# A change to a kernel

A Trainium2 kernel in raw Bass. Each change is traced through the code before it is run; then its result is given, and at the end why.

## The inputs

From the reference program:

~~~python
kernel_name = 'mk_xattn_ffn_d2_seqx_r8_8f30dc'
~~~

The reference program's inputs, by name, type and shape:

~~~text
x: float32 [8, 128, 512]
ctx_4096: float32 [8, 128, 512]
mask_Bx1x4096_ff1: float32 [8, 1, 512]
mask_1x1xSxS2_ff0: float32 [1, 1, 128, 128]
L0_xattn_Wq: float32 [64, 128]
L0_xattn_bq: float32 [64]
L0_xattn_Wk: float32 [64, 128]
L0_xattn_bk: float32 [64]
L0_xattn_Wv: float32 [64, 128]
L0_xattn_bv: float32 [64]
L0_xattn_Wo: float32 [128, 64]
L0_xattn_bo: float32 [128]
L0_ffn_w_gate: float32 [1376, 512]
L0_ffn_w_up: float32 [1376, 512]
L0_ffn_w_down: float32 [512, 1376]
L1_xattn_Wq: float32 [4096, 512]
L1_xattn_Wk: float32 [1024, 512]
L1_xattn_Wv: float32 [1024, 512]
L1_xattn_Wo: float32 [512, 4096]
L1_xattn_q_norm_w: float32 [128]
L1_xattn_k_norm_w: float32 [128]
L1_ffn_w12: float32 [1024, 512]
L1_ffn_b12: float32 [1024]
L1_ffn_w3: float32 [512, 512]
L1_ffn_b3: float32 [512]
~~~

## The kernel

This version passes the check below. Parts that the changes do not touch are left out, as marked.

~~~python
from contextlib import ExitStack
import concourse.bass as bass
from concourse import mybir
F32 = mybir.dt.float32
FR = mybir.dt.float32r
ACT = mybir.ActivationFunctionType
ALU = mybir.AluOpType
AX_X = mybir.AxisListType.X
P = 128
NB = 8
D = 512
KC = D // P
TOK = NB * P
HALF = TOK // 2
EPS = 1e-5
# ... lines 16 to 20 left out
KVH, GROUP, HD = 8, 4, 128
INTER = 1376
CH0 = (INTER + P - 1) // P
CH1 = D // P
def wait(eng, sem, value):
    if isinstance(value, int) and value <= 0:
        return
    eng.wait_ge(sem, value)
def build(nc, A, out):
    with ExitStack() as ctx:
# ... lines 31 to 34 left out
        ps = ctx.enter_context(nc.psum_tensor("ps", [P, 8, 512], F32))
# ... lines 36 to 38 left out
        ident = g_("ident", [P, P])
        ones_col = g_("ones_col", [P, 1])
        neghalf = g_("neghalf", [P, NB * 4])
        stats = g_("stats", [P, NB, 6])
        meanvar = g_("meanvar", [P, NB, 2])
        vareps = g_("vareps", [P, NB])
        rstd = g_("rstd", [P, NB])
        kT_dram = nc.dram_tensor("kT_scratch", (KVH, HD, TOK), F32, kind="Internal").ap()
        v_dram = nc.dram_tensor("v_scratch", (KVH, P, NB, HD), F32, kind="Internal").ap()
        with ExitStack() as l0:
# ... lines 49 to 93 left out
            gel_hi = a_("gel_hi", [E0, 2, 512], FR)
            gel_lo = a_("gel_lo", [E0, 2, 512], FR)
            delta0 = work0[:, 0].rearrange("p a s n -> p a (s n)")[:, 0:2]
        rest = ctx.enter_context(ExitStack())
# ... lines 98 to 114 stand in the diff
        pT_hi = r_("pT_hi", [P, 2, GROUP * P], FR)
        pT_lo = r_("pT_lo", [P, 2, GROUP * P], FR)
        mask1 = r_("mask1", [P, P])
        qvar = r_("qvar", [P, 4, GROUP])
        rq = r_("rq", [P, 2, 4, GROUP])
        negmax = r_("negmax", [P, NB, GROUP])
        psum1 = r_("psum1", [P, NB, GROUP])
        rden1 = r_("rden1", [P, NB, GROUP])
        b12 = r_("b12", [P, 2, CH1])
# ... lines 124 to 138 stand in the diff
            gT_lo = t_("gT_lo", [P, 2, 512], FR)
        names = """const_in x_in kvw_in0 kvw_in1 ctxT_in ctx_in mask_in maskb_ready maskb_in0 maskb_in1 kT_written v_written
            const_ready ident_zero ident_ready col_ready wst_hi_ready wst_lo_ready kvw_hi_ready kvw_lo_ready
            factor_ready stat_step l0_rstd_ready xn_ready xh_ready xl_ready th_ready tl_ready vaug_ready
            k_done k_copied ksum_ready krstd_step knorm_ready stack_done neghi_ready stack_ready v0_done
            v0_ready v_done v_copied kT_done kT_copied
# ... lines 145 to 154 stand in the diff
        FF = [{n: sem(f"ffn{i}_{n}") for n in (
# ... lines 156 to 161 stand in the diff
        def _(sp):
            for dst, src in ((wst_stage[:], A["wst"]), (stack_col[:, 0:6], A["stack_col"]), (wv0[:], A["wv0"]),
# ... lines 164 to 167 left out
            sp.dma_start(x[:], A["x"].rearrange("b p s -> p b s")).then_inc(S["x_in"], 16)
# ... lines 169 to 200 left out
            def ffn_load(i, c, slot):
                sp.wait_ge(FF[i]["wlo_ready"], c - 1)
                sp.dma_start(ffn_stage[:, slot], A[f"ffn{i}"][bass.ds(c, 1)].rearrange("a p n -> p (a n)"))\
                  .then_inc(FF[i][f"w_in{slot}"], 16)
            ffn_load(0, 2, 0)
            sp.wait_ge(S["x0_ready"], NB)
            sp.dma_start(mask1[:], A["mask1"]).then_inc(S["att_const_in"], 16)
            sp.dma_start(b12[:], A["b12"]).then_inc(S["att_const_in"], 16)
            sp.dma_start(b3[:], A["b3"].partition_broadcast(P)).then_inc(S["att_const_in"], 16)
            sp.wait_ge(S["kT_written"], 16 * NB)
            sp.wait_ge(S["v_written"], 16 * NB)
            def att_load(g):
# ... lines 213 to 220 stand in the diff
                sp.dma_start(wo_stage[:], A["wo"][bass.ds(g, 1)].rearrange("a p h n -> p (a h) n"))\
                  .then_inc(S["wo_in"], 16)
            att_load(0)
            with sp.Fori(3, CH0 - 1, 2) as c:
# ... lines 225 to 228 left out
            sp.wait_ge(FF[0]["wlo_ready"], CH0)
            for c in range(2):
                sp.dma_start(ffn_stage[:, c], A["ffn1"][c]).then_inc(FF[1][f"w_in{c}"], 16)
# ... lines 232 to 238 stand in the diff
        def _(pool):
            V = nc.gpsimd
            V.memset(ident[:], 0.0).then_inc(S["ident_zero"], 1)
            V.memset(neghalf[:], -0.5).then_inc(S["const_ready"], 1)
# ... lines 243 to 248 left out
            V.tensor_tensor(wst_lo[:], wst_stage[:], wst_hi[:].bitcast(F32), ALU.subtract).then_inc(S["wst_lo_ready"], 1)
            pool.wait_ge(S["const_ready"], 2)
            pool.wait_ge(S["stat_step"], 17)
            V.tensor_tensor(rstd[:], vareps[:], neghalf[:, 0:NB], ALU.pow).then_inc(S["l0_rstd_ready"], 1)
# ... lines 253 to 260 left out
            V.tensor_tensor(wkv_lo[:, 0], kv_stage, wkv_hi[:, 0].bitcast(F32), ALU.subtract).then_inc(S["kvw_lo_ready"], 1)
            pool.wait_ge(S["kvw_hi_ready"], 2)
            V.tensor_tensor(wkv_lo[:, 1], kv_stage, wkv_hi[:, 1].bitcast(F32), ALU.subtract).then_inc(S["kvw_lo_ready"], 1)
            def l0_step(b, last=False):
                pool.wait_ge(S["krstd_step"], 2 * b + 1)
                V.tensor_tensor(krstd[:], kvar[:], neghalf[:, 0:KVH], ALU.pow).then_inc(S["krstd_step"], 1)
                pool.wait_ge(S["krstd_step"], 2 * b + 2)
                wait(pool, S["kT_done"], 2 * b)
# ... lines 269 to 271 left out
                    lows(b + 1)
            l0_step(0)
# ... lines 274 to 289 stand in the diff
                        ffn_low(i, c + 1, 1)
                    ffn_low(i, n - 1, 0)
# ... lines 292 to 298 stand in the diff
                V.tensor_tensor(lo[:], stage[:], hi[:].bitcast(F32), ALU.subtract).then_inc(S[f"{name}_lo_ready"], 1)
            def q_rstd(g, half):
                pool.wait_ge(S["qvar_ready"], 2 * g + half + 1)
                V.tensor_tensor(rq[:, half], qvar[:], neghalf[:].rearrange("p (a b) -> p a b", b=GROUP)[:, 0:4],
                                ALU.pow).then_inc(S["rq_ready"], 1)
            def normalise(g, b):
                pool.wait_ge(S["rden_ready"], NB * g + b + 1)
                V.tensor_tensor(prob[:, b % 4], prob[:, b % 4],
# ... lines 307 to 313 stand in the diff
                    normalise(g, b)
                low("wo", wo_lo, wo_stage, wo_hi, g)
                q_rstd(g, 1)
                if not last:
                    low("wq", wq_lo, wq_stage, wq_hi, g + 1)
# ... lines 319 to 329 stand in the diff
            def copy(o, i):
                return nc.scalar.activation(o, i, ACT.Copy)
            act.wait_ge(S["const_in"], 16 * 8)
            copy(wst_hi[:], wst_stage[:]).then_inc(S["wst_hi_ready"], 1)
            copy(mask_sel[:], mask_sel_s[:]).then_inc(S["wst_hi_ready"], 1)
            copy(wo0_hi[:], wo0_stage[:]).then_inc(S["wo0_split"], 1)
            act.wait_ge(S["ctxT_in"], 16)
            copy(ctxT_hi[:], ctxT_stage[:]).then_inc(S["th_ready"], 1)
            act.wait_ge(S["xn_ready"], 1)
            copy(xn0_hi[:], xn0[:]).then_inc(S["xh_ready"], 1)
            act.wait_ge(S["kvw_in0"], 16)
            copy(wkv_hi[:, 0], kv_stage).then_inc(S["kvw_hi_ready"], 1)
# ... lines 342 to 396 left out
            for b in range(NB):
# ... lines 398 to 400 left out
                nc.scalar.activation(gel[:, b % 2], ps[0:E0, b % 2], ACT.Gelu).then_inc(S["gelu_ready"], 1)
                act.wait_ge(S["gelu_ready"], b + 1)
# ... lines 403 to 412 stand in the diff
                wait(act, FF[i]["down_done"], NB * (c - 1))
                copy(ffn_hi[:, slot], ffn_stage[:, slot]).then_inc(FF[i]["whi_ready"], 1)
            def ffn_act(i, c, slot, prefetch):
                for half in range(2):
                    act.wait_ge(FF[i]["gu_done"], 2 * c + half + 1)
                    wait(act, FF[i]["gated_ready"], 2 * c + half - 1)
                    bias = b12[:, 0, c:c + 1] if i == 1 else 0.0
                    nc.scalar.activation(silu[:, half], ps[:, half], ACT.Silu, bias=bias)\
                      .then_inc(FF[i]["silu_ready"], 1)
                    act.wait_ge(FF[i]["gated_ready"], 2 * c + half + 1)
                    wait(act, FF[i]["down_done"], NB * (c - 1) + 4 + 4 * half)
# ... lines 424 to 456 stand in the diff
                    e = nc.scalar.activation(prob[:, b % 4, h], prob[:, b % 4, h], ACT.Exp,
                                             bias=negmax[:, b, h:h + 1], accum_out=psum1[:, b, h:h + 1])
                e.then_inc(S["exp_ready"], 1)
            def p_part(g, b):
# ... lines 461 to 514 stand in the diff
            V = nc.vector
# ... lines 516 to 518 left out
            V.tensor_tensor(stack_col[:, 6:10].rearrange("p (a b) -> p a b", b=2),
# ... lines 520 to 536 stand in the diff
                                meanvar[:, bass.ds(b, 1), 0:1].rearrange("p a s -> p (a s)"),
                                rstd[:, bass.ds(b, 1)], ALU.subtract, ALU.mult).then_inc(S["xn_ready"], 1)
# ... lines 539 to 542 left out
                wait(dve, S["stack_done"], 4 * b)
                V.tensor_scalar(mask_bias[:], mask_step[:], MASKED, None, ALU.add).then_inc(S["maskb_ready"], 1)
# ... lines 545 to 548 left out
            V.tensor_tensor(wo0_lo[:], wo0_stage[:], wo0_hi[:].bitcast(F32), ALU.subtract).then_inc(S["wo0_split"], 1)
# ... lines 550 to 608 left out
            def add0(b):
                dve.wait_ge(S["wo0_done"], b + 1)
                dve.wait_ge(S[f"maskb_in{b % 2}"], 16 * (b // 2 + 1))
                V.scalar_tensor_tensor(delta0[:, b % 2], ps[:, 2 + b % 2], bo0[:], mask_b[:, b % 2],
                                       ALU.add, ALU.mult).then_inc(S["delta0_ready"], 1)
                dve.wait_ge(S["delta0_ready"], b + 1)
                V.tensor_tensor(x[:, b], x[:, b], delta0[:, b % 2], ALU.add).then_inc(S["x0_ready"], 1)
            gel_low(0)
            for b in range(NB):
# ... lines 618 to 637 stand in the diff
                dve.wait_ge(FF[i]["silu_ready"], 2 * c + half + 1)
                bias = b12[:, 1, c:c + 1] if i == 1 else 0.0
                wait(dve, FF[i]["glo_ready"], 2 * c + half - 1)
                V.scalar_tensor_tensor(gated[:, half], ps[:, 2 + half], bias, silu[:, half], ALU.add, ALU.mult)\
                 .then_inc(FF[i]["gated_ready"], 1)
# ... lines 643 to 674 stand in the diff
                V.tensor_scalar(qvar[:], ps[:, 7, 0:16].rearrange("p (b h) -> p b h", b=4), 1.0 / HD, EPS,
                                ALU.mult, ALU.add).then_inc(S["qvar_ready"], 1)
            def soft(g, b):
                n = 8 * g + b
                dve.wait_ge(S["s_done"], n + 1)
                dve.wait_ge(S["rq_ready"], 2 * g + b // 4 + 1)
                wait(dve, S["t_done"], n - 3)
# ... lines 682 to 688 left out
            def denominators(g, b):
                n = 8 * g + b
                dve.wait_ge(S["exp_ready"], n + 1)
                V.reciprocal(rden1[:, b], psum1[:, b]).then_inc(S["rden_ready"], 1)
# ... lines 693 to 699 stand in the diff
                dve.wait_ge(S["ohi_ready"], n + 1)
                V.tensor_tensor(oT_lo[:, b % 4], ps[:, 5].rearrange("p (h n) -> p h n", h=GROUP),
                                oT_hi[:, b % 4].bitcast(F32), ALU.subtract).then_inc(S["olo_ready"], 1)
            def x_add(g, t):
                n = 8 * g + t
                dve.wait_ge(S["wo_done"], n + 1)
# ... lines 706 to 757 stand in the diff
            def three(o, w_hi, w_lo, m_hi, m_lo, start, stop):
                T.matmul(o, w_hi, m_hi, start=start, stop=False)
                T.matmul(o, w_hi, m_lo, start=False, stop=False)
                return T.matmul(o, w_lo, m_hi, start=False, stop=stop)
            def project(o, w, bank, done):
# ... lines 763 to 765 left out
                last.then_inc(S[done], 1)
            def scores(pair, q):
                wait(pe, S["sub0_ready"], pair)
# ... lines 769 to 776 left out
            def spread(pair, q, bank):
# ... lines 778 to 784 left out
                def times_v(r):
                    pe.wait_ge(S[("t0_by_act", "t0_by_dve")[r % 2]], 2 * pair + r // 2 + 1)
                    for s in range(4):
                        head, patch = 4 * (s // 2) + r, s % 2
                        last = T.matmul(pv[:, patch, head], pT0[:, r, s], v_aug[:, 2 * q + patch, head],
                                        start=True, stop=True)
                    return last
# ... lines 792 to 863 left out
            for b in range(NB):
                if b + 1 < NB:
                    turn_o(b + 1)
                pe.wait_ge(S["gello_ready"], b + 1)
# ... lines 868 to 881 stand in the diff
                    for k in range(KC):
                        cols = slice(u * D + k * P, u * D + (k + 1) * P)
# ... lines 884 to 890 stand in the diff
                    wait(pe, FF[i]["x_added"], NB * c + t - 3)
                    toks = slice((t % 4) * P, (t % 4 + 1) * P)
# ... lines 893 to 916 stand in the diff
                if h == 0:
                    wait(pe, S["qvar_ready"], 2 * g + half)
                for b in range(4):
                    last = T.matmul(ps[:, 7, 4 * b + h:4 * b + h + 1], q_sq[:, h, b * P:(b + 1) * P], ones_col[:],
                                    start=True, stop=True)
                last.then_inc(S["ss_done"], 1)
# ... lines 923 to 943 stand in the diff
                if b == 0:
                    pe.wait_ge(S["v_lo_ready"], g + 1)
                pe.wait_ge(S["ptlo_ready"], n + 1)
                wait(pe, S["olo_ready"], n)
                three(ps[:, 5], v_hi[:, b], v_lo[:, b], pT_hi[:, b % 2], pT_lo[:, b % 2], True, True)\
                    .then_inc(S["pv_done"], 1)
            def output(g, t, after_output=False):
                n = 8 * g + t
                if t == 0:
# ... lines 953 to 959 stand in the diff
                    last = three(ps[:, t % 2], oT_hi[:, t % 4, h], oT_lo[:, t % 4, h], wo_hi[:, h], wo_lo[:, h],
                                 h == 0, h == GROUP - 1)
                last.then_inc(S["wo_done"], 1)
# ... lines 963 to 981 stand in the diff
                    if j >= 1:
                        square_sums(g, 1, j - 1)
# ... lines 984 to 1024 stand in the diff
    import concourse.bacc as _bacc
# ... lines 1026 to 1049 left out
    def ffn(gate, up, down):
        n = -(-gate.shape[0] // P)
        o = np.zeros((n, P, 3 * D), np.float32)
        for u, w in enumerate((gate, up)):
            full = np.zeros((n * P, D), np.float32)
            full[:w.shape[0]] = w
            o[:, :, u * D:(u + 1) * D] = full.reshape(n, P, KC, P).transpose(0, 3, 2, 1).reshape(n, P, D)
        full = np.zeros((n * P, D), np.float32)
        full[:down.shape[1]] = down.T
        o[:, :, 2 * D:] = full.reshape(n, P, D)
        return o
# ... lines 1061 to 1095 left out
~~~

## The check

Each version is built for the chip and then run in the instruction-level simulator with its race detector on. The run must end, and the outputs must be finite and agree with the reference within bounds. A version can fail by a data race, a semaphore race, a deadlock, NaN or inf, wrong values, a read of memory that it has not written, or a refusal by the build. The simulator fills memory that was never written with NaN and refuses most reads of bytes that still belong to an earlier tile.

## Change 1, to the kernel above

~~~diff
--- before.py
+++ after.py
@@ -98,17 +98,15 @@
         r_ = alloc(rest)
         hT_hi = r_("hT_hi", [P, KC, TOK], FR)
         hT_lo = r_("hT_lo", [P, KC, TOK], FR)
-        xn = r_("xn", [P, 2, D])
+        xn = r_("xn", [P, 4, D])
         wq_stage = r_("wq_stage", [P, GROUP, KC, P])
         wo_stage = r_("wo_stage", [P, GROUP, D])
-        kT_stage = r_("kT_stage", [P, TOK])
+        kT = r_("kT", [P, TOK])
         v_stage = r_("v_stage", [P, NB, HD])
         wq_hi = r_("wq_hi", [P, GROUP, KC, P], FR)
         wq_lo = r_("wq_lo", [P, GROUP, KC, P], FR)
         wo_hi = r_("wo_hi", [P, GROUP, D], FR)
         wo_lo = r_("wo_lo", [P, GROUP, D], FR)
-        kT_hi = r_("kT_hi", [P, TOK], FR)
-        kT_lo = r_("kT_lo", [P, TOK], FR)
         v_hi = r_("v_hi", [P, NB, HD], FR)
         v_lo = r_("v_lo", [P, NB, HD], FR)
         prob = r_("prob", [P, 4, GROUP, P])
@@ -124,15 +122,14 @@
         b3 = r_("b3", [P, D])
         with ExitStack() as att:
             t_ = alloc(att)
-            qT_hi = t_("qT_hi", [P, GROUP, HALF], FR)
-            qT_lo = t_("qT_lo", [P, GROUP, HALF], FR)
+            qT = t_("qT", [P, GROUP, HALF])
             q_sq = t_("q_sq", [P, GROUP, HALF])
             oT_hi = t_("oT_hi", [P, 4, GROUP, P], FR)
             oT_lo = t_("oT_lo", [P, 4, GROUP, P], FR)
         with ExitStack() as ff:
             t_ = alloc(ff)
-            ffn_hi = t_("ffn_hi", [P, 2, 3 * D], FR)
-            ffn_lo = t_("ffn_lo", [P, 2, 3 * D], FR)
+            ffn_w = t_("ffn_w", [P, 2, 2, 3 * D], FR)
+            ffn_hi, ffn_lo = ffn_w[:, :, 0], ffn_w[:, :, 1]
             silu = t_("silu", [P, 2, 512])
             gated = t_("gated", [P, 2, 512])
             gT_hi = t_("gT_hi", [P, 2, 512], FR)
@@ -145,10 +142,10 @@
             s0_done max0_ready sub0_ready exp0_ready t0_done t0_by_act t0_by_dve pv0_done rden0_ready o0_ready
             oT0_done gelu_ready gelhi_ready gello_ready wo0_done delta0_ready x0_ready wo0_split
             wq_in wo_in kT_in v_in att_const_in out_written
-            wq_hi_ready wq_lo_ready wo_hi_ready wo_lo_ready kT_hi_ready kT_lo_ready v_hi_ready v_lo_ready
-            q_done sq_ready qhi_ready qlo_ready ss_done qvar_ready rq_step rq_ready
+            wq_hi_ready wq_lo_ready wo_hi_ready wo_lo_ready v_hi_ready v_lo_ready
+            q_done sq_ready q_copied ss_done qvar_ready rq_step rq_ready
             s_done masked_ready negmax_ready exp_ready rden_ready pn_ready
-            t_done pthi_ready ptlo_ready pv_done ohi_ready olo_ready wo_done x_added""".split()
+            t_done pthi_ready ptlo_ready pv_done ohi_ready olo_ready wo_done x_added result_ready""".split()
         S = {n: sem(n) for n in names}
         LN = [{n: sem(f"ln{i}_{n}") for n in ("step", "rstd_ready", "xn_ready", "t_done", "hi_ready", "lo_ready")}
               for i in range(3)]
@@ -156,6 +153,8 @@
             "w_in0", "w_in1", "whi_ready", "wlo_ready", "gu_done", "silu_ready", "gated_ready", "ghi_ready",
             "glo_ready", "down_done", "x_added")} for i in range(2)]
         A_BANK, B_BANK = 6, 7
+        T_BANKS = 4, 6
+        LN_BANKS = (((1, 3), (1, 3)), ((2, 3), (2, 3)), ((2, 3), (1, 3)))
         scores0 = ps[:, 0:4, :].rearrange("p a (s n) -> p a s n", s=4)
         block = ctx.enter_context(nc.Block())
         @block.sync
@@ -213,8 +212,8 @@
                 wait(sp, S["wq_lo_ready"], g)
                 sp.dma_start(wq_stage[:], A["wq"][bass.ds(g, 1)].rearrange("a p h k n -> p (a h) k n"))\
                   .then_inc(S["wq_in"], 16)
-                wait(sp, S["kT_lo_ready"], g)
-                sp.dma_start(kT_stage[:], kT_dram[bass.ds(g, 1)].rearrange("a p n -> p (a n)")).then_inc(S["kT_in"], 16)
+                wait(sp, S["s_done"], 8 * g)
+                sp.dma_start(kT[:], kT_dram[bass.ds(g, 1)].rearrange("a p n -> p (a n)")).then_inc(S["kT_in"], 16)
                 wait(sp, S["v_lo_ready"], g)
                 sp.dma_start(v_stage[:], v_dram[bass.ds(g, 1)].rearrange("a p b d -> p (a b) d")).then_inc(S["v_in"], 16)
                 wait(sp, S["wo_lo_ready"], g)
@@ -232,7 +231,7 @@
             for c in range(2, CH1):
                 ffn_load(1, c, c % 2)
             for t in range(NB):
-                sp.wait_ge(FF[1]["x_added"], NB * (CH1 - 1) + t + 1)
+                sp.wait_ge(S["result_ready"], t + 1)
                 sp.dma_start(out[t], x[:, t]).then_inc(S["out_written"], 16)
             sp.wait_ge(S["out_written"], 16 * NB)
         @block.gpsimd
@@ -274,16 +273,20 @@
             with pool.Fori(1, NB - 1) as b:
                 l0_step(b)
             l0_step(NB - 1, last=True)
-            def ln_rstd(i):
-                pool.wait_ge(LN[i]["step"], 17)
-                V.tensor_tensor(rstd[:], vareps[:], neghalf[:, 0:NB], ALU.pow).then_inc(LN[i]["rstd_ready"], 1)
+            def ln_rstd(i, half):
+                pool.wait_ge(LN[i]["step"], 9 * half + 9)
+                tiles = slice(4 * half, 4 * half + 4)
+                V.tensor_tensor(rstd[:, tiles], vareps[:, tiles], neghalf[:, tiles], ALU.pow)\
+                 .then_inc(LN[i]["rstd_ready"], 1)
             def ffn_low(i, c, slot):
                 pool.wait_ge(FF[i]["whi_ready"], c + 1)
                 V.tensor_tensor(ffn_lo[:, slot], ffn_stage[:, slot], ffn_hi[:, slot].bitcast(F32), ALU.subtract)\
                  .then_inc(FF[i]["wlo_ready"], 1)
             def ffn(i, n):
-                for c in range(2):
-                    ffn_low(i, c, c)
+                ln_rstd(2 * i, 0)
+                ffn_low(i, 0, 0)
+                ln_rstd(2 * i, 1)
+                ffn_low(i, 1, 1)
                 if n > 4:
                     with pool.Fori(2, n - 1, 2) as c:
                         ffn_low(i, c, 0)
@@ -292,7 +295,6 @@
                 else:
                     for c in range(2, n):
                         ffn_low(i, c, c % 2)
-            ln_rstd(0)
             ffn(0, CH0)
             def low(name, lo, stage, hi, g):
                 pool.wait_ge(S[f"{name}_hi_ready"], g + 1)
@@ -307,7 +309,6 @@
                                 rden1[:, b].unsqueeze(2).broadcast_to([P, GROUP, P]), ALU.mult)\
                  .then_inc(S["pn_ready"], 1)
             def att_step(g, last=False):
-                low("kT", kT_lo, kT_stage, kT_hi, g)
                 q_rstd(g, 0)
                 low("v", v_lo, v_stage, v_hi, g)
                 for b in range(4):
@@ -319,11 +320,11 @@
                 for b in range(4, 8):
                     normalise(g, b)
             low("wq", wq_lo, wq_stage, wq_hi, 0)
-            ln_rstd(1)
+            ln_rstd(1, 0)
+            ln_rstd(1, 1)
             with pool.Fori(0, KVH - 1) as g:
                 att_step(g)
             att_step(KVH - 1, last=True)
-            ln_rstd(2)
             ffn(1, CH1)
         @block.scalar
         def _(act):
@@ -403,10 +404,11 @@
                 if b >= 2:
                     act.wait_ge(S["wo0_done"], b - 1)
                 copy(gel_hi[:, b % 2], gel[:, b % 2]).then_inc(S["gelhi_ready"], 1)
-            def ln(i):
-                for t in range(NB):
+            def ln(i, tiles):
+                for t in tiles:
                     act.wait_ge(LN[i]["t_done"], t + 1)
-                    copy(hT_hi[:, :, t * P:(t + 1) * P], ps[:, t % 2].rearrange("p (k n) -> p k n", k=KC))\
+                    copy(hT_hi[:, :, t * P:(t + 1) * P],
+                         ps[:, LN_BANKS[i][t // 4][t % 2]].rearrange("p (k n) -> p k n", k=KC))\
                         .then_inc(LN[i]["hi_ready"], 1)
             def ffn_high(i, c, slot):
                 act.wait_ge(FF[i][f"w_in{slot}"], 8 * c + (8 if slot else 16))
@@ -424,33 +426,32 @@
                     copy(gT_hi[:, half], gated[:, half]).then_inc(FF[i]["ghi_ready"], 1)
                     if half == 0 and prefetch:
                         ffn_high(i, c + 1, 1 - slot)
+            def high(name, hi, stage, g):
+                act.wait_ge(S[f"{name}_in"], 16 * (g + 1))
+                copy(hi[:], stage[:]).then_inc(S[f"{name}_hi_ready"], 1)
             def ffn(i, n):
                 ffn_high(i, 0, 0)
+                ln(2 * i, range(NB))
                 ffn_act(i, 0, 0, True)
                 if n > 4:
                     with act.Fori(1, n - 2, 2) as c:
                         ffn_act(i, c, 1, True)
                         ffn_act(i, c + 1, 0, True)
                     ffn_act(i, n - 2, 1, True)
+                    high("wq", wq_hi, wq_stage, 0)
                     ffn_act(i, n - 1, 0, False)
                 else:
                     for c in range(1, n):
                         ffn_act(i, c, c % 2, c < n - 1)
             act.wait_ge(S["kT_written"], 16 * NB)
             act.wait_ge(S["v_written"], 16 * NB)
-            ln(0)
+            act.wait_ge(S["x0_ready"], NB)
             ffn(0, CH0)
-            def high(name, hi, stage, g):
-                act.wait_ge(S[f"{name}_in"], 16 * (g + 1))
-                copy(hi[:], stage[:]).then_inc(S[f"{name}_hi_ready"], 1)
             def q_out(g, half, h):
                 n = 8 * g + 4 * half + h
                 act.wait_ge(S["q_done"], n + 1)
                 wait(act, S["ss_done"], n - 3)
                 nc.scalar.activation(q_sq[:, h], ps[:, h % 2], ACT.Square).then_inc(S["sq_ready"], 1)
-                if h == 0:
-                    wait(act, S["s_done"], 8 * g + 4 * half)
-                copy(qT_hi[:, h], ps[:, h % 2]).then_inc(S["qhi_ready"], 1)
             def exps(g, b):
                 act.wait_ge(S["negmax_ready"], 8 * g + b + 1)
                 for h in range(GROUP):
@@ -461,54 +462,56 @@
                 n = 8 * g + b
                 act.wait_ge(S["t_done"], n + 1)
                 wait(act, S["pv_done"], n - 1)
-                copy(pT_hi[:, b % 2], ps[:, 4]).then_inc(S["pthi_ready"], 1)
+                copy(pT_hi[:, b % 2], ps[:, T_BANKS[b % 2]]).then_inc(S["pthi_ready"], 1)
             def o_high(g, b):
                 n = 8 * g + b
                 act.wait_ge(S["pv_done"], n + 1)
                 wait(act, S["wo_done"], n - 3)
                 copy(oT_hi[:, b % 4], ps[:, 5].rearrange("p (h n) -> p h n", h=GROUP)).then_inc(S["ohi_ready"], 1)
             def att_step(g, first=False, last=False):
-                if first:
-                    high("kT", kT_hi, kT_stage, g)
                 for j in range(4):
                     q_out(g, 0, j)
-                    if not first:
+                    if first:
+                        ln(1, [4 + j])
+                    else:
+                        if j == 0:
+                            exps(g - 1, 7)
                         p_part(g - 1, 4 + j)
-                        if j == 0:
-                            high("kT", kT_hi, kT_stage, g)
-                        else:
+                        if j >= 1:
                             o_high(g - 1, 3 + j)
                 if not first:
                     o_high(g - 1, 7)
                 high("v", v_hi, v_stage, g)
-                for j in range(4):
+                for j in range(3):
                     exps(g, j)
                 if not first:
                     act.wait_ge(S["wo_done"], 8 * g)
                 high("wo", wo_hi, wo_stage, g)
                 for j in range(4):
                     q_out(g, 1, j)
+                    if j == 0:
+                        exps(g, 3)
                     p_part(g, j)
                     if j >= 1:
                         o_high(g, j - 1)
-                o_high(g, 3)
                 if not last:
                     act.wait_ge(S["q_done"], 8 * g + 8)
                     high("wq", wq_hi, wq_stage, g + 1)
-                for j in range(4, 8):
+                o_high(g, 3)
+                for j in range(4, 7):
                     exps(g, j)
-            high("wq", wq_hi, wq_stage, 0)
-            ln(1)
+            ln(1, range(4))
             att_step(0, first=True)
             with act.Fori(1, KVH - 1) as g:
                 att_step(g)
             att_step(KVH - 1, last=True)
+            exps(KVH - 1, 7)
             for j in range(4):
                 p_part(KVH - 1, 4 + j)
                 if j >= 1:
                     o_high(KVH - 1, 3 + j)
             o_high(KVH - 1, 7)
-            ln(2)
+            act.wait_ge(S["s_done"], NB * KVH)
             ffn(1, CH1)
         @block.vector
         def _(dve):
@@ -520,17 +523,19 @@
                             stack_col[:, 0:4].rearrange("p (a b) -> p a b", b=2),
                             stack_col[:, 4:6].unsqueeze(1).broadcast_to([P, 2, 2]), ALU.mult)\
              .then_inc(S["col_ready"], 1)
-            def layer_stats(s, before):
-                for t in range(NB):
-                    before(t)
-                    V.bn_stats(stats[:, t], x[:, t]).then_inc(s, 1)
-                for t in range(NB):
-                    dve.wait_ge(s, t + 1)
-                    a = V.bn_aggr(meanvar[:, t], stats[:, t])
-                    a.then_inc(s, 1)
-                dve.wait_ge(s, 2 * NB)
-                V.tensor_scalar(vareps[:], meanvar[:, :, 1], EPS, None, ALU.add).then_inc(s, 1)
-            layer_stats(S["stat_step"], lambda t: dve.wait_ge(S["x_in"], 16) if t == 0 else None)
+            def tile_stats(s, t):
+                V.bn_stats(stats[:, t], x[:, t]).then_inc(s, 1)
+            def variances(s, tiles, done):
+                for n, t in enumerate(tiles):
+                    dve.wait_ge(s, done + n + 1)
+                    V.bn_aggr(meanvar[:, t], stats[:, t]).then_inc(s, 1)
+                dve.wait_ge(s, done + 2 * len(tiles))
+                V.tensor_scalar(vareps[:, tiles[0]:tiles[-1] + 1], meanvar[:, tiles[0]:tiles[-1] + 1, 1], EPS, None,
+                                ALU.add).then_inc(s, 1)
+            dve.wait_ge(S["x_in"], 16)
+            for t in range(NB):
+                tile_stats(S["stat_step"], t)
+            variances(S["stat_step"], range(NB), 0)
             def normal0(b):
                 wait(dve, S["xl_ready"], b)
                 V.tensor_scalar(xn0[:], x[:, bass.ds(b, 1)].rearrange("p a s -> p (a s)"),
@@ -618,20 +623,23 @@
                 if b + 1 < NB:
                     gel_low(b + 1)
                 add0(b)
-            def ln(i, before):
-                layer_stats(LN[i]["step"], before)
-                dve.wait_ge(LN[i]["rstd_ready"], 1)
-                def xn_tile(t):
-                    if t >= 2:
-                        dve.wait_ge(LN[i]["t_done"], t - 1)
-                    V.tensor_scalar(xn[:, t % 2], x[:, t], meanvar[:, t, 0:1], rstd[:, t:t + 1],
+            def ln_stat(i, t, sem_x, added):
+                dve.wait_ge(sem_x, added)
+                tile_stats(LN[i]["step"], t)
+            def ln_var(i, half):
+                variances(LN[i]["step"], range(4 * half, 4 * half + 4), 9 * half)
+            def ln_normal(i, half):
+                dve.wait_ge(LN[i]["rstd_ready"], half + 1)
+                for t in range(4 * half, 4 * half + 4):
+                    if half:
+                        dve.wait_ge(LN[i]["t_done"], t - 3)
+                    V.tensor_scalar(xn[:, t % 4], x[:, t], meanvar[:, t, 0:1], rstd[:, t:t + 1],
                                     ALU.subtract, ALU.mult).then_inc(LN[i]["xn_ready"], 1)
-                xn_tile(0)
-                for t in range(NB):
-                    if t + 1 < NB:
-                        xn_tile(t + 1)
+            def ln_low(i, half):
+                for t in range(4 * half, 4 * half + 4):
                     dve.wait_ge(LN[i]["hi_ready"], t + 1)
-                    V.tensor_tensor(hT_lo[:, :, t * P:(t + 1) * P], ps[:, t % 2].rearrange("p (k n) -> p k n", k=KC),
+                    V.tensor_tensor(hT_lo[:, :, t * P:(t + 1) * P],
+                                    ps[:, LN_BANKS[i][half][t % 2]].rearrange("p (k n) -> p k n", k=KC),
                                     hT_hi[:, :, t * P:(t + 1) * P].bitcast(F32), ALU.subtract)\
                      .then_inc(LN[i]["lo_ready"], 1)
             def ffn_gate(i, c, half):
@@ -643,32 +651,57 @@
                 dve.wait_ge(FF[i]["ghi_ready"], 2 * c + half + 1)
                 V.tensor_tensor(gT_lo[:, half], gated[:, half], gT_hi[:, half].bitcast(F32), ALU.subtract)\
                  .then_inc(FF[i]["glo_ready"], 1)
-            def ffn_add(i, c, half):
+            def ffn_add(i, c, half, after=lambda t: None):
                 for t in range(4 * half, 4 * half + 4):
                     dve.wait_ge(FF[i]["down_done"], NB * c + t + 1)
                     V.tensor_tensor(x[:, t], x[:, t], ps[:, 4 + t % 4], ALU.add).then_inc(FF[i]["x_added"], 1)
-            def ffn_step(i, c, first=False):
-                ffn_gate(i, c, 0)
-                if not first:
+                for t in range(4 * half, 4 * half + 4):
+                    after(t)
+            def ffn(i, n, ln_next=None):
+                ln_normal(2 * i, 1)
+                ln_low(2 * i, 1)
+                ffn_gate(i, 0, 0)
+                ffn_gate(i, 0, 1)
+                ffn_add(i, 0, 0)
+                def step(c):
+                    ffn_gate(i, c, 0)
                     ffn_add(i, c - 1, 1)
-                ffn_gate(i, c, 1)
-                ffn_add(i, c, 0)
-            def ffn(i, n):
-                ffn_step(i, 0, first=True)
+                    ffn_gate(i, c, 1)
+                    ffn_add(i, c, 0)
                 if n > 4:
-                    with dve.Fori(1, n) as c:
-                        ffn_step(i, c)
+                    with dve.Fori(1, n - 1) as c:
+                        step(c)
                 else:
-                    for c in range(1, n):
-                        ffn_step(i, c)
-                ffn_add(i, n - 1, 1)
-            ln(0, lambda t: dve.wait_ge(S["x0_ready"], t + 1))
-            ffn(0, CH0)
-            def q_low(g, half, h):
+                    for c in range(1, n - 1):
+                        step(c)
+                def stat(t):
+                    if ln_next is not None:
+                        ln_stat(ln_next, t, FF[i]["x_added"], NB * (n - 1) + t + 1)
+                ffn_gate(i, n - 1, 0)
+                ffn_add(i, n - 2, 1)
+                ffn_add(i, n - 1, 0, stat)
+                if ln_next is not None:
+                    ln_var(ln_next, 0)
+                ffn_gate(i, n - 1, 1)
+                if ln_next is not None:
+                    ln_normal(ln_next, 0)
+                ffn_add(i, n - 1, 1, stat)
+                if ln_next is not None:
+                    ln_var(ln_next, 1)
+                    ln_low(ln_next, 0)
+            for half in range(2):
+                for t in range(4 * half, 4 * half + 4):
+                    ln_stat(0, t, S["x0_ready"], t + 1)
+                ln_var(0, half)
+            ln_normal(0, 0)
+            ln_low(0, 0)
+            ffn(0, CH0, ln_next=1)
+            def q_copy(g, half, h):
                 n = 8 * g + 4 * half + h
-                dve.wait_ge(S["qhi_ready"], n + 1)
-                V.tensor_tensor(qT_lo[:, h], ps[:, h % 2], qT_hi[:, h].bitcast(F32), ALU.subtract)\
-                 .then_inc(S["qlo_ready"], 1)
+                dve.wait_ge(S["sq_ready"], n + 1)
+                if h == 0:
+                    wait(dve, S["s_done"], 8 * g + 4 * half)
+                V.tensor_copy(qT[:, h], ps[:, h % 2]).then_inc(S["q_copied"], 1)
             def q_var(g, half):
                 dve.wait_ge(S["ss_done"], 8 * g + 4 * half + 4)
                 wait(dve, S["rq_ready"], 2 * g + half)
@@ -693,7 +726,7 @@
             def p_part(g, b):
                 n = 8 * g + b
                 dve.wait_ge(S["pthi_ready"], n + 1)
-                V.tensor_tensor(pT_lo[:, b % 2], ps[:, 4], pT_hi[:, b % 2].bitcast(F32), ALU.subtract)\
+                V.tensor_tensor(pT_lo[:, b % 2], ps[:, T_BANKS[b % 2]], pT_hi[:, b % 2].bitcast(F32), ALU.subtract)\
                  .then_inc(S["ptlo_ready"], 1)
             def o_low(g, b):
                 n = 8 * g + b
@@ -706,52 +739,71 @@
                 V.tensor_tensor(x[:, t], x[:, t], ps[:, t % 2], ALU.add).then_inc(S["x_added"], 1)
             def att_step(g, first=False):
                 for j in range(4):
-                    q_low(g, 0, j)
-                    if not first:
+                    q_copy(g, 0, j)
+                    if first:
+                        ln_one(4 + j)
+                    else:
+                        if j == 0:
+                            denominators(g - 1, 7)
                         p_part(g - 1, 4 + j)
                         if j >= 1:
                             o_low(g - 1, 3 + j)
-                if not first:
-                    o_low(g - 1, 7)
                 for j in range(4):
                     if not first:
                         x_add(g - 1, 4 + j)
+                        if j == 0:
+                            o_low(g - 1, 7)
                     if j == 0:
                         q_var(g, 0)
                     soft(g, j)
                     if j >= 1:
                         denominators(g, j - 1)
-                denominators(g, 3)
                 for j in range(4):
-                    q_low(g, 1, j)
+                    q_copy(g, 1, j)
+                    if j == 0:
+                        denominators(g, 3)
                     p_part(g, j)
                     if j >= 1:
                         o_low(g, j - 1)
-                o_low(g, 3)
                 for j in range(4):
                     x_add(g, j)
                     if j == 0:
+                        o_low(g, 3)
                         q_var(g, 1)
                     soft(g, 4 + j)
                     if j >= 1:
                         denominators(g, 4 + j - 1)
-                denominators(g, 7)
-            ln(1, lambda t: dve.wait_ge(FF[0]["x_added"], NB * (CH0 - 1) + t + 1))
+            def ln_one(t):
+                dve.wait_ge(LN[1]["hi_ready"], t + 1)
+                V.tensor_tensor(hT_lo[:, :, t * P:(t + 1) * P],
+                                ps[:, LN_BANKS[1][1][t % 2]].rearrange("p (k n) -> p k n", k=KC),
+                                hT_hi[:, :, t * P:(t + 1) * P].bitcast(F32), ALU.subtract)\
+                 .then_inc(LN[1]["lo_ready"], 1)
+            ln_normal(1, 1)
             dve.wait_ge(S["att_const_in"], 48)
             att_step(0, first=True)
             with dve.Fori(1, KVH) as g:
                 att_step(g)
+            denominators(KVH - 1, 7)
             for j in range(4):
                 p_part(KVH - 1, 4 + j)
                 if j >= 1:
                     o_low(KVH - 1, 3 + j)
+                ln_stat(2, j, S["x_added"], NB * (KVH - 1) + j + 1)
+            x_add(KVH - 1, 4)
             o_low(KVH - 1, 7)
+            ln_var(2, 0)
+            ln_normal(2, 0)
+            for j in range(1, 4):
+                x_add(KVH - 1, 4 + j)
             for j in range(4):
-                x_add(KVH - 1, 4 + j)
-            ln(2, lambda t: dve.wait_ge(S["x_added"], NB * (KVH - 1) + t + 1))
-            V.tensor_tensor(x[:], x[:], b3[:].unsqueeze(1).broadcast_to([P, NB, D]), ALU.add).then_inc(S["stat_step"], 1)
-            dve.wait_ge(S["stat_step"], 18)
+                ln_stat(2, 4 + j, S["x_added"], NB * (KVH - 1) + 5 + j)
+            ln_var(2, 1)
+            ln_low(2, 0)
             ffn(1, CH1)
+            for t in range(NB):
+                dve.wait_ge(FF[1]["x_added"], NB * (CH1 - 1) + t + 1)
+                V.tensor_tensor(x[:, t], x[:, t], b3[:], ALU.add).then_inc(S["result_ready"], 1)
         @block.tensor
         def _(pe):
             T = nc.tensor
@@ -868,14 +920,14 @@
                 wait(pe, S["delta0_ready"], b - 1)
                 three(ps[:, 2 + b % 2], wo0_hi[:], wo0_lo[:], gel_hi[:, b % 2], gel_lo[:, b % 2], True, True)\
                     .then_inc(S["wo0_done"], 1)
-            def ln(i):
-                for t in range(NB):
-                    pe.wait_ge(LN[i]["xn_ready"], t + 1)
-                    wait(pe, LN[i]["lo_ready"], t - 1)
-                    for k in range(KC):
-                        last = T.transpose(ps[:, t % 2, k * P:(k + 1) * P], xn[:, t % 2, k * P:(k + 1) * P], ident[:])
-                    last.then_inc(LN[i]["t_done"], 1)
-            def gate_up(i, c, slot, half):
+            def ln_turn(i, t):
+                pe.wait_ge(LN[i]["xn_ready"], t + 1)
+                wait(pe, LN[i]["lo_ready"], t - 1)
+                bank = LN_BANKS[i][t // 4][t % 2]
+                for k in range(KC):
+                    last = T.transpose(ps[:, bank, k * P:(k + 1) * P], xn[:, t % 4, k * P:(k + 1) * P], ident[:])
+                last.then_inc(LN[i]["t_done"], 1)
+            def gate_up(i, c, slot, half, between=lambda u: None):
                 pe.wait_ge(FF[i]["wlo_ready"], c + 1)
                 wait(pe, FF[i]["gated_ready"], 2 * c + half - 1)
                 for u, bank in ((0, half), (1, 2 + half)):
@@ -884,7 +936,9 @@
                         toks = slice(half * HALF, (half + 1) * HALF)
                         last = three(ps[:, bank], ffn_hi[:, slot, cols], ffn_lo[:, slot, cols],
                                      hT_hi[:, k, toks], hT_lo[:, k, toks], k == 0, k == KC - 1)
-                last.then_inc(FF[i]["gu_done"], 1)
+                    if u == 1:
+                        last.then_inc(FF[i]["gu_done"], 1)
+                    between(u)
             def down(i, c, slot, half):
                 pe.wait_ge(FF[i]["glo_ready"], 2 * c + half + 1)
                 for t in range(4 * half, 4 * half + 4):
@@ -893,24 +947,36 @@
                     three(ps[:, 4 + t % 4], gT_hi[:, half, toks], gT_lo[:, half, toks],
                           ffn_hi[:, slot, 2 * D:], ffn_lo[:, slot, 2 * D:], True, True)\
                         .then_inc(FF[i]["down_done"], 1)
-            def ffn_step(i, c, slot, first=False):
-                gate_up(i, c, slot, 0)
-                if not first:
+            def ffn(i, n):
+                for t in range(4):
+                    ln_turn(2 * i, t)
+                pe.wait_ge(LN[2 * i]["lo_ready"], 4)
+                def turn_two(u):
+                    ln_turn(2 * i, 4 + 2 * u)
+                    ln_turn(2 * i, 5 + 2 * u)
+                gate_up(i, 0, 0, 0, turn_two)
+                pe.wait_ge(LN[2 * i]["lo_ready"], NB)
+                gate_up(i, 0, 0, 1)
+                down(i, 0, 0, 0)
+                def step(c, slot):
+                    gate_up(i, c, slot, 0)
                     down(i, c - 1, 1 - slot, 1)
-                gate_up(i, c, slot, 1)
-                down(i, c, slot, 0)
-            def ffn(i, n):
-                pe.wait_ge(LN[i * 2]["lo_ready"], NB)
-                ffn_step(i, 0, 0, first=True)
+                    gate_up(i, c, slot, 1)
+                    down(i, c, slot, 0)
                 if n > 4:
-                    with pe.Fori(1, n, 2) as c:
-                        ffn_step(i, c, 1)
-                        ffn_step(i, c + 1, 0)
+                    with pe.Fori(1, n - 2, 2) as c:
+                        step(c, 1)
+                        step(c + 1, 0)
+                    step(n - 2, 1)
                 else:
-                    for c in range(1, n):
-                        ffn_step(i, c, c % 2)
-                down(i, n - 1, (n - 1) % 2, 1)
-            ln(0)
+                    for c in range(1, n - 1):
+                        step(c, c % 2)
+                slot = (n - 1) % 2
+                gate_up(i, n - 1, slot, 0)
+                down(i, n - 2, 1 - slot, 1)
+                down(i, n - 1, slot, 0)
+                gate_up(i, n - 1, slot, 1)
+                down(i, n - 1, slot, 1)
             ffn(0, CH0)
             def square_sums(g, half, h):
                 pe.wait_ge(S["sq_ready"], 8 * g + 4 * half + h + 1)
@@ -923,21 +989,20 @@
             def score(g, b):
                 n = 8 * g + b
                 if b == 0:
-                    pe.wait_ge(S["kT_lo_ready"], g + 1)
+                    pe.wait_ge(S["kT_in"], 16 * (g + 1))
                 if b % 4 == 0:
-                    pe.wait_ge(S["qlo_ready"], n + 4)
+                    pe.wait_ge(S["q_copied"], n + 4)
                 wait(pe, S["masked_ready"], n - 1)
                 for h in range(GROUP):
                     q, k = slice((b % 4) * P, (b % 4 + 1) * P), slice(b * P, (b + 1) * P)
-                    last = three(ps[:, 2 + b % 2, h * P:(h + 1) * P], qT_hi[:, h, q], qT_lo[:, h, q],
-                                 kT_hi[:, k], kT_lo[:, k], True, True)
+                    last = T.matmul(ps[:, 2 + b % 2, h * P:(h + 1) * P], qT[:, h, q], kT[:, k], start=True, stop=True)
                 last.then_inc(S["s_done"], 1)
             def turn_p(g, b):
                 n = 8 * g + b
                 pe.wait_ge(S["pn_ready"], n + 1)
-                wait(pe, S["ptlo_ready"], n)
+                wait(pe, S["ptlo_ready"], n - 1)
                 for h in range(GROUP):
-                    last = T.transpose(ps[:, 4, h * P:(h + 1) * P], prob[:, b % 4, h], ident[:])
+                    last = T.transpose(ps[:, T_BANKS[b % 2], h * P:(h + 1) * P], prob[:, b % 4, h], ident[:])
                 last.then_inc(S["t_done"], 1)
             def times_v(g, b):
                 n = 8 * g + b
@@ -953,7 +1018,7 @@
                     pe.wait_ge(S["wo_lo_ready"], g + 1)
                 pe.wait_ge(S["olo_ready"], n + 1)
                 if t % 4 < 2 and not after_output:
-                    pe.wait_ge(S["qlo_ready"], 8 * g + (7 if t < 4 else 11) + t % 4)
+                    pe.wait_ge(S["q_copied"], 8 * g + (7 if t < 4 else 11) + t % 4)
                 else:
                     pe.wait_ge(S["x_added"], n - 1)
                 for h in range(GROUP):
@@ -963,19 +1028,23 @@
             def att_step(g, first=False):
                 for j in range(4):
                     queries_after(g, 0, j, first)
+                    if first:
+                        ln_turn(1, 4 + j)
                     if j >= 1:
                         square_sums(g, 0, j - 1)
                     if not first:
                         turn_p(g - 1, 4 + j)
                         if j >= 1:
                             times_v(g - 1, 3 + j)
-                if not first:
-                    times_v(g - 1, 7)
                 for j in range(4):
                     if not first:
                         output(g - 1, 4 + j)
+                        if j == 0:
+                            times_v(g - 1, 7)
                     if j == 0:
                         square_sums(g, 0, 3)
+                        if first:
+                            pe.wait_ge(LN[1]["lo_ready"], NB)
                     score(g, j)
                 for j in range(4):
                     queries_after(g, 1, j, first)
@@ -984,41 +1053,40 @@
                     turn_p(g, j)
                     if j >= 1:
                         times_v(g, j - 1)
-                times_v(g, 3)
                 for j in range(4):
                     output(g, j)
                     if j == 0:
+                        times_v(g, 3)
                         square_sums(g, 1, 3)
                     score(g, 4 + j)
             def queries_after(g, half, h, first):
                 n = 8 * g + 4 * half + h
                 pe.wait_ge(S["wq_lo_ready"], g + 1)
                 if h >= 2:
-                    pe.wait_ge(S["qlo_ready"], n - 1)
+                    pe.wait_ge(S["q_copied"], n - 1)
                 elif half == 0 and not first:
                     pe.wait_ge(S["x_added"], 8 * g - 5 + h)
                 elif half == 1 and not first:
                     pe.wait_ge(S["x_added"], 8 * g - 1 + h)
                 elif half == 1:
-                    pe.wait_ge(S["qlo_ready"], 3 + h)
+                    pe.wait_ge(S["q_copied"], 3 + h)
                 for k in range(KC):
                     toks = slice(half * HALF, (half + 1) * HALF)
                     last = three(ps[:, h % 2], wq_hi[:, h, k], wq_lo[:, h, k], hT_hi[:, k, toks], hT_lo[:, k, toks],
                                  k == 0, k == KC - 1)
                 last.then_inc(S["q_done"], 1)
-            ln(1)
-            pe.wait_ge(LN[1]["lo_ready"], NB)
+            for t in range(4):
+                ln_turn(1, t)
+            pe.wait_ge(LN[1]["lo_ready"], 4)
             att_step(0, first=True)
             with pe.Fori(1, KVH) as g:
                 att_step(g)
+            turn_p(KVH - 1, 4)
             for j in range(4):
-                turn_p(KVH - 1, 4 + j)
-                if j >= 1:
-                    times_v(KVH - 1, 3 + j)
-            times_v(KVH - 1, 7)
-            for j in range(4):
+                if j < 3:
+                    turn_p(KVH - 1, 5 + j)
+                times_v(KVH - 1, 4 + j)
                 output(KVH - 1, 4 + j, after_output=True)
-            ln(2)
             ffn(1, CH1)
 def kernel(**inputs):
     import numpy as np
~~~

### Trace

1. Hunks in order.
- Allocation: `xn` 2→4 tiles; `kT` [P,TOK] F32 replaces `kT_stage/kT_hi/kT_lo`; `qT` F32 replaces the pair; `ffn_w` [P,2,2,1536] holds hi and lo per slot.
- Names: `q_copied`, `result_ready` added; kT and qhi/qlo semaphores removed. `T_BANKS` = 4,6; `LN_BANKS`.
- sp: kT load waits `s_done` 8g; output waits `result_ready`.
- pool: `ln_rstd(i, half)`, moved into `ffn` for LN 0 and LN 2; kT low removed.
- act: `ln(i, tiles)`, `ffn_high` before `ln`, wq high inside `ffn(0)`, exps 3 and 7 deferred, wq high before `o_high(g, 3)`.
- vector: halved statistics, peeled last FFN chunk, `q_copy`, late b3.
- tensor: `ln_turn`, turns between gate and up, last chunk reordered, fp32 score, `times_v` 3 and 7 after an output.

2. Space and aliasing. Per partition `xn` grows 4 KiB and the kT pair frees 8 KiB, so the rest shrinks by 4 KiB. att is now 32 KiB: qT 0–8, q_sq 8–16, oT_hi 16–24, oT_lo 24–32. ff is: slot 0 hi 0–6, lo 6–12; slot 1 hi 12–18, lo 18–24; silu 24–28, gated 28–32, gT 32–40. Does `ffn_high(1,0,0)`, now early, hit live att data? It writes 0–6, only qT, after `act.wait_ge(S["s_done"], NB * KVH)` = 64. Pool's lo 6–12 hits qT and q_sq; the last `square_sums` precede the last score in the PE stream, and the skill's TensorE page says MATMULs complete in program order. Slot 1 hi (12–18) reaches oT_hi, but `ffn_act(1,0)` first waits `gu_done` 1, after every output. Closed.

3. Do loads into moved addresses hit l0 buffers still being written to DRAM? mask1, b12 and b3 follow `ffn_load(0, 2, 0)`, which waits `wlo_ready` 1; that follows act's `ffn_high`, after `kT_written` and `v_written` at 16*NB. Ordered. `xn` (32–40 KiB in) is written by vector after `x0_ready` 8 only; the l0 layout that its new 4 KiB covers is left out, so it stays a residual doubt.

4. Step counts. `variances(..., done)` with done = 9*half: half 0 has 4 stats, 4 aggregates (wait 8), vareps = 9; half 1 has 13, 17, 18. Pool waits 9 and 18. Layer 0 still ends at 17, pool's constant. LN 1 puts stats 0–3, var, then stats 4–7, so no later stat enters an earlier count. Closed.

5. LN 0. vector: `ln_normal(0,0)` waits `rstd_ready` 1; PE turns 0–3 into banks 1,3, waiting `lo_ready` t-1. gate_up(0,0) uses banks 0 and 2, with turns 4,5 then 6,7 into 1,3 between. These need `xn_ready` 5..8, so `rstd_ready` 2, so pool past `ffn_low(0,0,0)`, which needs `whi_ready` 1; act issues `ffn_high` before `ln`. No cycle. `xn` slot t%4 is rewritten after `t_done` t-3, the turn of tile t-4. gate_up(0,1) uses 1,3 after `lo_ready` 8.

6. FFN loops, n = 11. PE Fori(1,9,2) covers 1..8, then step(9,1), last chunk 10 on slot 0; vector covers 1..9; act covers 1..8, then 9, 10. n = 4: PE 1,2, last 3 on slot 1. Last-chunk order on PE: gate 0, down(n-2,1), down(n-1,0), gate 1, down(n-1,1). vector: gate 0, add(n-2,1), add(n-1,0), gate 1, add 1. down(10,0) at t=0 waits `x_added` 77, met by add(9,1). gate_up(10,1) waits `gated_ready` 20; act's half 1 waits `down_done` 80, already issued. Closed.

7. LN 1 against the end of FFN 0. Banks are 2,3. Bank 2 was last read by gated(10,0), bank 3 by gated(10,1); `ln_normal(1,0)` follows that `ffn_gate`, so `xn_ready` orders the turn. hT tile 0 is rewritten by act after `t_done` 1, behind all gate_ups. Bank 7, last read by the final `ffn_add`, is rewritten by square_sums after PE's `lo_ready` 4, which vector gives after that add. Queries use banks 0,1; silu has read both, through `glo_ready`. Scores enter 2,3 after `lo_ready` NB. Half-0 queries read only tokens of tiles 0–3.

8. q and kT. act squares bank h%2, vector copies after `sq_ready` n+1, so two engines do not meet in the bank; PE rewrites after `q_copied` n-1. qT is overwritten after `s_done` 8g+4half. score waits `q_copied` n+4 and `kT_in` 16(g+1); kT of g loads after `s_done` 8g. sp order wq, kT, v, wo then wq(g+1): each wait is met by step g-1 or earlier, so nothing in step g feeds its own load. Both score operands are F32, as in the q_sq product, and the target is PSUM. Closed.

9. Middle step g = 3. Query 0 waits `x_added` 19 (tile 2 of g=2), query 1 waits 20. `turn_p(2,7)` needs exps and denominators 7: act does `exps(g-1,7)` after q_out 0, vector `denominators` after q_copy 0, both earlier. T bank b%2: turn n waits `ptlo_ready` n-1, which is tile n-2. output(2,4) waits `q_copied` 27 and olo of tile 4 (vector j=1), then `times_v(2,7)` follows; vector does x_add 4 then `o_low` 7. Same order, no cycle. Second half: output(3,0) waits olo 25 and `q_copied` 31; `times_v(3,3)` follows it; act's `o_high(3,3)` follows high wq, whose `wq_in` needs only a load already permitted. prob slot 3 is reused by soft after `t_done` n-3, so the deferred exps do not collide.

10. Tail. PE: turn 4; turn 5, tv 4, out 4; turn 6, tv 5, out 5; turn 7, tv 6, out 6; tv 7, out 7. out 6 waits `x_added` 61, given by x_add(7,4), which vector reaches after o_low 6, fed by tv 6 before out 6. out 7 waits 62, x_add 5, after `ln_normal(2,0)`; that needs `rstd_ready` 1, pool past normalise 7, fed by `denominators(KVH - 1, 7)`. Met. LN 2 half 0 banks 2,3: the last scores were read by soft before `ln_normal`. Half 1 banks 1,3: bank 1 was read by x_add 7 before `ln_normal(2,1)`; gate_up(1,0)'s bank 0 was read by x_add 6 before `ln_low(2,0)`.

11. Output. b3 is added per tile after `x_added` 24+t+1, and sp waits `result_ready` t+1. Adding it last leaves the sum and the LN input unchanged. Semaphores touched have one incrementing engine each.

12. Weighing. Every changed count, bank and alias closes. The riskiest access is the early `ffn_high(1,0,0)` over qT, closed by `act.wait_ge(S["s_done"], NB * KVH)`. The doubt left is the wider `xn` over l0 buffers whose layout is left out. A pass is forecast.

Verdict before the run: it passes the check (chance of passing: 86 in 100).

### Result

The version passed the check.

## Why change 1 passed

A near version deadlocked:

~~~text
DeadlockException: Deadlock detected!
simulate(): machine quiescent with 54 timeline(s) still parked — deadlock:
  core 0 I-139: parked on SemWait { wait: SyncWait { sync_type: semaphore, id: 216, ant_name: Some("ffn0_wlo_ready"), wait_mode: sem_ge_imm, wait_value: Some(1), wait_reg: None }, receive_overhead_ns: 0 }
  core 0 I-1665: parked on SemWait { wait: SyncWait { sync_type: semaphore, id: 199, ant_name: Some("ln0_hi_ready"), wait_mode: sem_ge_imm, wait_value: Some(5), wait_reg: None }, receive_overhead_ns: 7 }
[cut]
~~~

From that version to this one (the hunks that bear on the fault; 9 others are left out):

~~~diff
--- before.py
+++ after.py
@@ -407,6 +405,6 @@
                     act.wait_ge(S["wo0_done"], b - 1)
                 copy(gel_hi[:, b % 2], gel[:, b % 2]).then_inc(S["gelhi_ready"], 1)
-            def ln(i):
-                for t in range(NB):
+            def ln(i, tiles):
+                for t in tiles:
                     act.wait_ge(LN[i]["t_done"], t + 1)
                     copy(hT_hi[:, :, t * P:(t + 1) * P],
@@ -429,6 +427,10 @@
                     if half == 0 and prefetch:
                         ffn_high(i, c + 1, 1 - slot)
+            def high(name, hi, stage, g):
+                act.wait_ge(S[f"{name}_in"], 16 * (g + 1))
+                copy(hi[:], stage[:]).then_inc(S[f"{name}_hi_ready"], 1)
             def ffn(i, n):
                 ffn_high(i, 0, 0)
+                ln(2 * i, range(NB))
                 ffn_act(i, 0, 0, True)
                 if n > 4:
@@ -437,4 +439,5 @@
                         ffn_act(i, c + 1, 0, True)
                     ffn_act(i, n - 2, 1, True)
+                    high("wq", wq_hi, wq_stage, 0)
                     ffn_act(i, n - 1, 0, False)
                 else:
@@ -499,6 +501,5 @@
                 for j in range(4, 7):
                     exps(g, j)
-            high("wq", wq_hi, wq_stage, 0)
-            ln(1)
+            ln(1, range(4))
             att_step(0, first=True)
             with act.Fori(1, KVH - 1) as g:
~~~

The easiest break is a wait ring at the start of FFN 0. The tensor engine turns tiles 4 to 7 only inside `gate_up(i, 0, 0, 0, turn_two)`, and that call first waits `pe.wait_ge(FF[i]["wlo_ready"], c + 1)`, here 1. The low part waits `whi_ready` 1, which comes from the scalar engine's `ffn_high(i, 0, 0)`. In this version that line stands before `ln(2 * i, range(NB))`, so the weights are split before the scalar engine blocks on tile 4.

The near version ran `ln(0)` over all eight tiles before `ffn(0, CH0)`. There the scalar engine waits `t_done` 5, the turn of tile 4 waits behind `gate_up`, `gate_up` waits `wlo_ready` 1, and that waits for the `ffn_high` queued behind `ln(0)`. The message fits: one instruction is parked on `ffn0_wlo_ready` 1, another on `ln0_hi_ready` 5, likely `ln_low(0, 1)` on the vector engine. Whether I-139 is the tensor engine or the load in `ffn_load(0, 2, 0)` is not named; both wait for 1.

The change also adds `act.wait_ge(S["x0_ready"], NB)` and the wait for `s_done` at `NB * KVH`, since the early split no longer follows all turns. The second only states an order that the scalar engine already has: `o_high(KVH - 1, 7)` waits `pv_done` 64, and `times_v(KVH - 1, 7)` stands behind every score in the tensor queue. The rule, that a queue stops at an unmet wait, comes from the code and the message.

On a chip. No chip run of this version is shown, and a pass in the simulator leaves that open.

The trace in hindsight. The forecast was right. Step 5 decided it: "act issues `ffn_high` before `ln`" is the line that breaks the near version's ring, though the step came to it through `rstd_ready` 2 rather than `gate_up`'s own wait for `wlo_ready` 1.

Step 3 is false in "written by vector after `x0_ready` 8 only": `ln_normal` also waits `rstd_ready` 1, which the pool engine gives after `l0_step(NB - 1, last=True)`. Step 1's "turns between gate and up" holds for tiles 4 and 5 only: `between(u)` runs after each of the two products, so tiles 6 and 7 are turned after the up product.

The other counts recompute: 77, 20 and 80 in step 6; 19, 20, 27, 25 and 31 in step 9; 61 and 62 in step 10. Step 3's doubt over the wider `xn` rested on the left-out l0 layout; the pass settles it for the simulator only.

To carry over. When work of one engine is moved into the middle of another step of the same engine, as these turns into `gate_up`, follow each wait of that step back to its producer and check that the producer is not queued behind a wait for the moved work.
